# A change to a kernel

A Trainium2 kernel in raw Bass. Each change is traced through the code before it is run; then its result is given, and at the end why.

## The inputs

The reference program's inputs, by name, type and shape:

~~~text
x: float32 [3125, 256]
src: int32 [103125]
dst: int32 [103125]
edge_attr_2: float32 [103125, 2]
edge_type_16: int32 [103125]
L0_gnn_W_forward: float32 [64, 256]
L0_gnn_W_reverse: float32 [64, 256]
L0_gnn_attn_forward: float32 [1, 4, 64]
L1_gnn_W_self: float32 [256, 256]
L1_gnn_W_neigh: float32 [256, 256]
L2_gnn_Wf: float32 [16, 256, 256]
L2_gnn_Wb: float32 [16, 256, 256]
L2_gnn_loop_weight: float32 [256, 256]
L2_gnn_forward_bias: float32 [256]
L2_gnn_backward_bias: float32 [256]
L2_gnn_self_bias: float32 [256]
L3_gnn_W_P_w: float32 [256, 128]
L3_gnn_W_P_b: float32 [128]
L3_gnn_W_pos: float32 [1, 128]
L3_gnn_q1: float32 [128, 128]
L3_gnn_k1: float32 [128, 128]
L3_gnn_v1: float32 [128, 128]
L3_gnn_ln1_s: float32 [128]
L3_gnn_ln1_b: float32 [128]
L3_gnn_q2: float32 [128, 128]
L3_gnn_k2: float32 [128, 128]
L3_gnn_v2: float32 [128, 128]
L3_gnn_ln2_s: float32 [128]
L3_gnn_ln2_b: float32 [128]
L3_gnn_inv_w: float32 [128, 256]
L3_gnn_inv_b: float32 [256]
~~~

## The kernel

This version passes the check below. Parts that the changes do not touch are left out, as marked.

~~~python
from contextlib import ExitStack
import concourse.bass as bass
from concourse import mybir
def gnn_program(nc, x, src, dst, src_real, etype, attr, wf, wr, wft, wrt, attnt, w_self, w_neigh, rel_f, rel_b, loop_w,
                bias_f, bias_b, bias_self, wp, wp_b, w_pos, q1, k1, v1, ln1_s, ln1_b, q2, k2, v2, ln2_s, ln2_b,
                inv_w, inv_b, out, layers=4):
    f32, i32 = mybir.dt.float32, mybir.dt.int32
    ALU, ACT, AX = mybir.AluOpType, mybir.ActivationFunctionType, mybir.AxisListType
    P = 128
    N, C = 3125, 256
    NP = x.shape[0]
    NB = NP // P
# ... lines 13 to 15 left out
    G = 4
    R = 4
    T = -(-(EC + NB) // (G * R)) * G * R
    NG = T // G
    TP = T + 1
    HEADS, F0 = 4, 64
    HEADS_DVE = 2
    ROW0 = F0 + HEADS
# ... lines 24 to 37 left out
    KD, KS = 5, 3
# ... lines 39 to 42 left out
    with ctx:
# ... lines 44 to 48 left out
        def sem(name):
            if name not in sems:
                sems[name] = ctx.enter_context(nc.semaphore(name))
            return sems[name]
        def after(eng, name, value):
            if not (isinstance(value, int) and value <= 0):
                eng.wait_ge(sem(name), value)
# ... lines 56 to 74 left out
        acc = sb("acc", [P, 6600])
# ... lines 76 to 93 left out
        small = sb("small", [P, 3 * 104])
# ... lines 95 to 103 left out
        max0 = sb("max0", [P, R * G * HEADS])
# ... lines 105 to 119 left out
        x3 = x_sb[:, :].rearrange("p (b c) -> p b c", c=C)
# ... lines 121 to 125 left out
        key_i = acc[:, 0:EC].bitcast(i32)
        kb_i = acc[:, EC:2 * EC].bitcast(i32)
        other_i = acc[:, 3 * EC:4 * EC].bitcast(i32)
        etype_i = acc[:, 4 * EC:5 * EC].bitcast(i32)
        prod = acc[:, 5 * EC:6 * EC]
# ... lines 131 to 133 left out
        scratch_gd = [acc[:, i * EC:(i + 1) * EC] for i in (2, 3, 4, 6)]
# ... lines 135 to 142 left out
        node_sc = big1[:, OWN + 3 * T:OWN + 3 * T + NB * 2 * HEADS].rearrange("p (b w a) -> p b w a", w=2, a=HEADS)
        iota_t = slots_s[0:32, 0:T]
        sc0 = att[:, :, :].rearrange("p a b -> p (a b)")[:, 0:R * G * HEADS].rearrange("p (r w) -> p r w", r=R)
        low = small[:, 236:240]
        ranges = small[:, 240:244]
        shift = small[:, 244:248]
        under = small[:, 248:252]
        eps0 = small[:, 252:256]
        raw0 = small[:, 272:272 + G * HEADS]
        next_i = small[0:P - 1, 300:301].bitcast(i32)
        next_f = small[0:P - 1, 301:302]
        falls = small[:, 302:304]
# ... lines 155 to 161 left out
        tab1 = acc[:, 0:5 * 512]
# ... lines 163 to 187 left out
        WP, WP_POS, LN1_S, LN1_B, LN2_S, LN2_B, EPS5, EPS6 = [cols[:, i:i + 1] for i in range(8)]
# ... lines 189 to 196 left out
        def bc(ap, shape):
            return ap.to_broadcast(shape)
# ... lines 199 to 232 left out
        def one_hot(dve, s, slots, words, n, h):
            loc = slots[:, bass.ds(n * (G * words), G * words)].rearrange("p (t w) -> p t w", w=words)[:, :, 2:3]
            nc.vector.tensor_tensor(onehot[:, h, :, :], bc(here[s].unsqueeze(1), [P, G, P]),
                                    bc(loc, [P, G, P]), ALU.is_equal).then_inc(sem(of(s, "tile_onehot")), 1)
# ... lines 237 to 252 left out
        def adder(dve, s, block, n, width, before=None):
            of_tile = tile_blocks(block, n, mybir.EngineType.DVE)
            sums, adds = G // SUMS[s], G // ADDS[s]
            def add(k):
# ... lines 257 to 263 left out
                added = nc.vector.tensor_tensor(acc[:, bass.ds(b * width, width)], acc[:, bass.ds(b * width, width)],
# ... lines 265 to 310 left out
        def dense_act(act, s):
# ... lines 312 to 315 left out
            def body(it, more=True):
# ... lines 317 to 323 left out
                if s == "d0":
                    for j in range(5):
                        after(act, "block_out", first[s] + 5 * it + j + 1)
                        nc.scalar.activation(
                            node_sc[:, bass.ds(5 * it + j, 1), :, :].rearrange("p b w a -> p (b w) a"),
                            ps[:, 2 + j, 0:2 * ROW0].rearrange("p (w c) -> p w c", w=2)[:, :, F0:ROW0], ACT.Copy)\
                            .then_inc(sem("d0_sc"), 1)
                        nc.scalar.activation(tab0[:, bass.ds((5 * it + j) * (2 * ROW0), 2 * ROW0)], ps[:, 2 + j, 0:2 * ROW0],
                                             ACT.Copy).then_inc(sem("block_ev"), 1)
# ... lines 333 to 371 left out
        def sort_keys(dve, link):
# ... lines 373 to 380 left out
            nc.vector.scalar_tensor_tensor(r3_i[:, :, 1], etype_i, float(NP), other_i, ALU.mult, ALU.add)\
# ... lines 382 to 390 left out
        def rank_bin(dve, b, steps):
# ... lines 392 to 397 left out
            nc.vector.scalar_tensor_tensor(scan, scan, base[:, bass.ds(b, 1)], mask, ALU.add, ALU.mult).then_inc(steps, 1)
# ... lines 399 to 408 left out
        def sort_tiles(dve, link):
# ... lines 410 to 412 left out
            link(nc.vector.scalar_tensor_tensor(tend[0:NB, 2:3], tend[0:NB, 0:1], -float(P),
                                                ps[0:NB, 0, COLUMN:COLUMN + 1], ALU.mult, ALU.add))
# ... lines 415 to 419 left out
            link(nc.vector.tensor_scalar(base[:, 0:NB], base[:, 0:NB], float(P), after_tiles - 1.0, ALU.mult, ALU.add))
# ... lines 421 to 426 left out
        def blocks_of_tiles(dve, link):
            dve.wait_ge(sem("sort_blocks"), 2)
            for half in range(2):
                part = slice(half * (T // 2), (half + 1) * (T // 2))
                link(nc.vector.tensor_copy(block_d[0:1, part], ps[0:1, 4 + half, 0:T // 2]))
                link(nc.vector.tensor_scalar(tile_block[:, part], ps[:, 4 + half, 0:T // 2], float(P), None, ALU.mult))
# ... lines 433 to 468 left out
        def pure_chunks(dve, link):
# ... lines 470 to 475 left out
            link(nc.vector.tensor_scalar(mixed, pure, -1.0, 1.0, ALU.mult, ALU.add))
            link(nc.vector.tensor_tensor(bin_c, bin_c, pure, ALU.mult))
            link(nc.vector.tensor_scalar(bin_c, bin_c, -1.0, float(FULL_KEY), ALU.mult, ALU.add))
            link(nc.vector.tensor_scalar(pure, bin_c, float(NB), None, ALU.is_lt))
            link(nc.vector.tensor_tensor_scan(upto, pure, pure, 0.0, ALU.add, ALU.max))
        def mixed_chunks(dve, link):
            link(nc.vector.tensor_tensor(left.rearrange("p (c w) -> p c w", w=CHUNK),
                                         kept[:, 0:SW].rearrange("p (c w) -> p c w", w=CHUNK),
                                         bc(mixed.unsqueeze(2), [P, NCH, CHUNK]), ALU.mult))
        def single_bins(dve, link):
            link(nc.vector.tensor_scalar(single_i, singles.bitcast(i32), KEY_BIT, None, ALU.logical_shift_right))
            link(nc.vector.tensor_copy(bin_s, single_i))
            link(nc.vector.tensor_scalar(bin_s, bin_s, -1.0, float(FULL_KEY), ALU.mult, ALU.add))
        def count_codes(dve, bins, eq, counts, width, link):
            link(nc.vector.tensor_tensor(eq, bc(iota[:, 0:NB].unsqueeze(2), [P, NB, width]),
                                         bc(bins.unsqueeze(1), [P, NB, width]), ALU.is_equal))
            link(nc.vector.tensor_reduce(counts[:, 0:NB], eq, AX.X, ALU.add))
        def code_tables(dve, link):
# ... lines 494 to 502 left out
            link(nc.vector.scalar_tensor_tensor(tab_c[:, 0:NB], base[:, 0:NB], float(P // CHUNK), tab_c[:, 0:NB], ALU.mult, ALU.add))
# ... lines 504 to 507 left out
            link(nc.vector.scalar_tensor_tensor(tab_s[:, 0:NB], base[:, 0:NB], float(P), tab_s[:, 0:NB], ALU.mult, ALU.add))
            link(nc.vector.tensor_copy(cnt[:, 0:NB], ps[:, 5, TOTAL_C:TOTAL_C + NB]))
            link(nc.vector.scalar_tensor_tensor(tab_s[:, 0:NB], cnt[:, 0:NB], float(CHUNK), tab_s[:, 0:NB], ALU.mult, ALU.add))
        def code_rows(dve, bins, eq, table, before, look, pos, junk, to, width, link):
            link(nc.vector.tensor_tensor(eq, eq, bc(table[:, 0:NB].unsqueeze(2), [P, NB, width]), ALU.mult))
            link(nc.vector.tensor_reduce(look, eq.rearrange("p s c -> p c s"), AX.X, ALU.add))
            link(nc.vector.scalar_tensor_tensor(junk, bins, float(NB), to, ALU.is_ge, ALU.mult))
            link(nc.vector.scalar_tensor_tensor(pos, bins, float(NB), before, ALU.is_lt, ALU.mult))
# ... lines 516 to 567 left out
        def all_max_dve(dve, name, out, link):
            dve.sem_inc(sem("all_max"), 1)
            dve.wait_ge(sem("all_max_rows"), ALL_MAX[name])
            link(nc.vector.tensor_reduce(small[0:HEADS, 8:9], ps[0:HEADS, 7, 0:P], AX.X, ALU.max))
            link(nc.vector.tensor_scalar(small[0:HEADS, 16:16 + HEADS], ident[0:HEADS, 0:HEADS], small[0:HEADS, 8:9], None, ALU.mult))
            dve.sem_inc(sem("all_max_diag"), 1)
            dve.wait_ge(sem("all_max_all"), ALL_MAX[name])
            link(nc.vector.tensor_copy(out, ps[:, 7, P:P + HEADS]))
        def all_max_pe(pe, name):
            pe.wait_ge(sem("all_max"), ALL_MAX[name])
            nc.tensor.transpose(ps[0:HEADS, 7, 0:P], small[:, 0:HEADS], ident[:, :]).then_inc(sem("all_max_rows"), 1)
            pe.wait_ge(sem("all_max_diag"), ALL_MAX[name])
            nc.tensor.matmul(ps[:, 7, P:P + HEADS], ones[0:HEADS, :], small[0:HEADS, 16:16 + HEADS], start=True, stop=True)\
                .then_inc(sem("all_max_all"), 1)
        W0 = HEADS * F0 + HEADS
        W0D = W0 + 1
        def e0_act(act, s):
            def reverse(n, h):
                after(act, of(s, "e0_ms"), n - R + 1)
                after(act, of(s, f"rows_ready{h}"), gathered(s, n, h))
                for k in range(G):
                    last = nc.scalar.activation(lin0[:, h, k, :], rows4[:, h, k, ROW0:2 * ROW0], ACT.Copy,
                                                scale=slots_d[:, bass.ds(n * (G * KD) + (k * KD + 4), 1)])
                last.then_inc(sem(of(s, "e0_reverse")), 1)
            def exponents(n, h):
                after(act, of(s, "e0_scores"), n + 1)
                after(act, of(s, "group_sum"), n - R + 1)
                nc.scalar.activation(msgA[:, h, :, HEADS * F0:W0], sc0[:, h, :].rearrange("p (g a) -> p g a", a=HEADS),
                                     ACT.Exp).then_inc(sem(of(s, "e0_p")), 1)
                after(act, of(s, "e0_p"), n + 1)
                for k in range(G):
                    for a in range(HEADS_DVE, HEADS):
                        last = nc.scalar.activation(msgA[:, h, k, a * F0:(a + 1) * F0], ms0[:, h, k, 0:F0], ACT.Copy,
                                                    scale=msgA[:, h, k, HEADS * F0 + a:HEADS * F0 + a + 1])
# ... lines 602 to 608 left out
        def e0_sums(pe, s):
            def body(n, h):
                after(pe, of(s, "e0_weighted"), n + 1)
                after(pe, of(s, "e0_weighted_act"), n + 1)
                sum_group(pe, s, n, h, W0D, lambda k: msgA[:, h, k, 0:W0D])
            return body
        def e0_dve(dve, s):
            def weighted(n, h):
                after(dve, of(s, "e0_p"), n + 1)
                nc.vector.tensor_tensor(
                    msgA[:, h, :, 0:HEADS_DVE * F0].rearrange("p g (a f) -> p g a f", f=F0),
                    bc(ms0[:, h, :, 0:F0].unsqueeze(2), [P, G, HEADS_DVE, F0]),
                    bc(msgA[:, h, :, HEADS * F0:HEADS * F0 + HEADS_DVE].unsqueeze(3), [P, G, HEADS_DVE, F0]),
                    ALU.mult).then_inc(sem(of(s, "e0_weighted")), 1)
            def step(n, h):
                older = not isinstance(n, int) or n > 1
                add = adder(dve, s, block_d, n - 2, W0D) if older else lambda k: None
# ... lines 626 to 630 left out
                nc.vector.tensor_tensor(ms0[:, h, :, :], rows4[:, h, :, 0:ROW0], bc(rec[:, :, 3:4], [P, G, ROW0]), ALU.mult)
# ... lines 632 to 639 left out
                own = ms0[:, h, :, F0:ROW0]
                raw = raw0.rearrange("p (g a) -> p g a", a=HEADS)
                nc.vector.scalar_tensor_tensor(raw, own, 0.2, own, ALU.mult, ALU.max)
                add(1)
                dve.drain()
                nc.vector.tensor_tensor(sc0[:, h, :].rearrange("p (g a) -> p g a", a=HEADS), raw,
                                        bc(shift.unsqueeze(1), [P, G, HEADS]), ALU.subtract).then_inc(sem(of(s, "e0_scores")), 1)
                after(dve, of(s, "group_sum"), n - R + 1)
                places = bc(rec[:, :, 2:3], [P, G, P])
                heres = bc(iota[:, :].unsqueeze(1), [P, G, P])
# ... lines 650 to 656 left out
            def finish():
                weighted(NG - 1, (NG - 1) % R)
                add_group(dve, s, block_d, NG - 2, W0D)
                add_group(dve, s, block_d, NG - 1, W0D)
                dve.wait_ge(sem(of(s, "group_added")), NG)
            return step, finish
        CHUNKS = [(0, 2), (2, 5), (5, 10), (10, 15), (15, 20), (20, 25)]
        CHUNK_OF = [c for c, (a, b) in enumerate(CHUNKS) for _ in range(a, b)]
        STARTS = {a: c for c, (a, b) in enumerate(CHUNKS)}
        LASTS = {b - 1: c for c, (a, b) in enumerate(CHUNKS)}
        STRETCH = {"t2": 0, "t3": 1, "t4": 2}
        NORMED = {"t0": 0, "t1": 1, "t2": 2, "t3": 3, "t4": 4, "t5": 0}
        def tr(s, name):
            return ("t5_" if s == "t5" else "t_") + name
        def per_norm(s, value):
            return NB * NORMED[s] + value
        def per_block(s, value):
            return NB * STRETCH[s] + value
        def per_chunk(s, value):
            return len(CHUNKS) * NORMED[s] + value
        def slots_after(lag):
            steps = []
            for m in range(NB):
                steps.append(max(CHUNKS[CHUNK_OF[m]][1] - 1 + lag, steps[-1] + 1 if steps else 0))
            return {step: m for m, step in enumerate(steps)}
        chain = [0]
        def done(ins):
            chain[0] += 1
            ins.then_inc(sem("vector"), 1)
            return chain[0]
        def link(ins):
            nc.vector.wait_ge(sem("vector"), done(ins))
# ... lines 689 to 714 stand in the diff
                    nc.vector.tensor_tensor(x_of(m), x_of(m), ps[:, out_bank(m), 0:C], ALU.add)
                    left[m] = ps[:, out_bank(m), C:2 * C]
                for r in range(MAXK // 8):
                    work = {m: msg[:, (m % 2 * 2 + r % 2) * C:(m % 2 * 2 + r % 2 + 1) * C] for m in pair}
                    for m in pair:
                        after(dve, "d1_top", last.get(m, 0))
                        dve.nop(nofuse=True)
                        last[m] = step(nc.vector.max(top8[:, m % 2 * 2 + r % 2, :], left[m]))
                    for m in pair:
                        after(dve, "d1_top", last[m])
                        dve.nop(nofuse=True)
                        last[m] = step(nc.vector.match_replace(work[m], top8[:, m % 2 * 2 + r % 2, :], left[m], LOWEST))
                        left[m] = work[m]
                for m in pair:
                    after(dve, "d1_top", last[m])
                    if m // 5 > 1 and m % 5 < 2:
                        after(dve, f"top_stored{m // 5 % 2}", 16 * (m // 10))
                    nc.vector.scalar_tensor_tensor(tab1[:, m % 10 * C:(m % 10 + 1) * C], left[m], LOWEST,
                                                   ps[:, out_bank(m), C:2 * C], ALU.is_equal, ALU.mult).then_inc(sem("block_ev"), 1)
        def top_rows_act(act):
            def turned(m):
# ... lines 736 to 750 stand in the diff
                after(pe, "d1_xt", m - 1)
                for k in range(2):
                    last = nc.tensor.transpose(ps[:, m % 2, k * P:(k + 1) * P], x_of(m)[:, k * P:(k + 1) * P], ident[:, :])
                last.then_inc(sem("d1_turned"), 1)
            def product(m):
                after(pe, "d1_xt", m + 1)
                if m >= OUT_BANKS:
                    after(pe, "block_ev", first["d1"] + m - OUT_BANKS + 1)
                for k in range(2):
                    last = nc.tensor.matmul(ps[:, out_bank(m), :], xts[:, m % 5, k * P:(k + 1) * P], wring[:, 0, k, :],
                                            start=(k == 0), stop=(k == 1))
                last.then_inc(sem("d1_out"), 1)
            for m in range(NB + 1):
                if m < NB:
                    turn(m)
                if m > 0:
                    product(m - 1)
        SLOT2, SLOT3 = slots_after(3), slots_after(2)
        STEPS2, STEPS3 = max(SLOT2) + 4, max(SLOT3) + 4
        def moments_in(store):
            return (store[:, 0:NB * 6].rearrange("p (b w) -> p b w", w=6), store[:, NB * 6:NB * 8].rearrange("p (b w) -> p b w", w=2),
                    store[:, NB * 8:NB * 9], store[:, NB * 9:NB * 10], store[:, NB * 10:NB * 11])
        MOMENTS = {"t0": moments_in(moments), "t1": moments_in(moments), "t2": moments_in(moments), "t3": moments_in(moments), "t4": moments_in(moments), "t5": moments_in(big1)}
        def stats_block(s, m, src):
            stat6, _, _, _, _ = MOMENTS[s]
            return done(nc.vector.bn_stats(stat6[:, m, :], src))
        def mean_block(dve, s, m, stats):
            stat6, mean_var, _, _, _ = MOMENTS[s]
            after(dve, "vector", stats)
            nc.vector.bn_aggr(mean_var[:, m, :], stat6[:, m, :]).then_inc(sem(tr(s, "mean")), 1)
        def root_chunk(act, s, c, eps):
            a, b = CHUNKS[c]
            _, mean_var, std, _, _ = MOMENTS[s]
            after(act, tr(s, "mean"), per_norm(s, b))
            nc.scalar.activation(std[:, a:b], mean_var[:, a:b, 1], ACT.Sqrt, bias=eps).then_inc(sem(tr(s, "root")), 1)
        def scale_chunk(dve, s, c):
            a, b = CHUNKS[c]
            _, mean_var, std, rstd, shifted = MOMENTS[s]
            after(dve, tr(s, "root"), per_chunk(s, c + 1))
            link(nc.vector.reciprocal(rstd[:, a:b], std[:, a:b]))
            nc.vector.scalar_tensor_tensor(shifted[:, a:b], mean_var[:, a:b, 0], -1.0, rstd[:, a:b], ALU.mult, ALU.mult)\
                .then_inc(sem(tr(s, "scale")), 1)
        def norm_block(act, s, m, dst, src):
            _, _, _, rstd, shifted = MOMENTS[s]
            after(act, tr(s, "scale"), per_chunk(s, CHUNK_OF[m] + 1))
            nc.scalar.activation(dst, src, ACT.Identity, bias=shifted[:, m:m + 1], scale=rstd[:, m:m + 1])\
                .then_inc(sem(tr(s, "normed")), 1)
        def x_of(m):
            return x_sb[:, m * C:(m + 1) * C]
# ... lines 800 to 817 left out
                .then_inc(sem(tr(s, "q")), 1)
            after(pe, tr(s, "tabled"), per_block(s, m - 1))
            nc.tensor.matmul(ps[:, KV_BANK[m % 2], 0:2 * D], embt_of(m), weights[:, D:3 * D], start=True, stop=True)\
                .then_inc(sem(tr(s, "kv")), 1)
        def clear_sums(pool, ready):
            pool.wait_ge(sem(ready), NB)
            pool.memset(acc[:, 0:NB * W3], 0.0).then_inc(sem("acc_zero"), 1)
        UNITS = [tuple(range(m, min(m + 2, NB))) for m in range(0, NB, 2)]
        UNIT_AT = {step: UNITS[m // 2] for step, m in SLOT2.items() if m in (UNITS[m // 2][-1],)}
        TURN_BANK = [5, 6, 7]
        def project_out(dve, q, m, s):
            g = m // 5
            slot = (s * (NB // 5) + g) % 2
            after(dve, "pf_mm", NB * q + m + 1)
            if m % 5 == 0:
                if isinstance(q, int):
                    after(dve, f"pf_stored{slot}", 32 * ((q * (NB // 5) + g) // 2))
                else:
                    after(dve, f"pf_stored{slot}", (q - s) * (16 * (NB // 5)) + 32 * ((s * (NB // 5) + g) // 2))
            nc.vector.tensor_tensor(
                projtab[:, slot, m % 5, :].rearrange("p (r c) -> p r c", r=2),
                ps[:, m % 5, :].rearrange("p (r c) -> p r c", r=2),
                bc(bias[:, 1, :].unsqueeze(1), [P, 2, C]), ALU.add).then_inc(sem("pf_ev"), 1)
        def project_in(pe, q, m, s):
            after(pe, "pf_ev", NB * q + m - 4)
            for k in range(2):
                last = nc.tensor.matmul(ps[:, m % 5, :], xt_all[:, k, m * P:(m + 1) * P], wring[:, s, k, :],
                                        start=(k == 0), stop=(k == 1))
            last.then_inc(sem("pf_mm"), 1)
        def relate_dve(dve):
            a1 = acc[:, 0:NB * C].rearrange("p (b w) -> p b w", w=C)
            deg, share = small[:, 128:128 + NB], small[:, 160:160 + NB]
            link(nc.vector.tensor_scalar(share, deg, 1.0, None, ALU.max))
            link(nc.vector.reciprocal(share, share))
            stats = {}
            for s in range(STEPS2):
                if s < NB:
                    nc.vector.scalar_tensor_tensor(x_of(s), a1[:, s, 0:C], share[:, s:s + 1], x_of(s), ALU.mult, ALU.add)\
                        .then_inc(sem("t1_x"), 1)
                if 0 <= s - 1 < NB:
                    after(dve, "t1_x", s)
                    stats[s - 1] = stats_block("t1", s - 1, x_of(s - 1))
                if 0 <= s - 2 < NB:
                    mean_block(dve, "t1", s - 2, stats[s - 2])
                if s - 3 in LASTS:
                    scale_chunk(dve, "t1", LASTS[s - 3])
                for m in UNIT_AT.get(s - 3, ()):
                    project_out(dve, 0, m, 0)
        def relate_act(act):
            def turned(u):
                after(act, "xt_turned", u[-1] + 1)
                nc.scalar.activation(xt_all[:, :, u[0] * P:(u[-1] + 1) * P].rearrange("p k (i n) -> p i k n", n=P),
                                     ps[:, TURN_BANK[u[0] // 2 % 3], 0:len(u) * C].rearrange("p (i k n) -> p i k n", k=2, n=P),
                                     ACT.Copy).then_inc(sem("xt_all"), len(u))
            for s in range(STEPS2):
                if s - 2 in LASTS:
                    root_chunk(act, "t1", LASTS[s - 2], EPS5)
                if s in SLOT2:
                    norm_block(act, "t1", SLOT2[s], x_of(SLOT2[s]), x_of(SLOT2[s]))
                if s - 1 in UNIT_AT:
                    turned(UNIT_AT[s - 1])
        def relate_pe(pe):
            def turn(m):
                after(pe, tr("t1", "normed"), per_norm("t1", m + 1))
                after(pe, "xt_all", m // 2 * 2 - 4)
                for k in range(2):
                    last = nc.tensor.transpose(ps[:, TURN_BANK[m // 2 % 3], (m % 2 * 2 + k) * P:(m % 2 * 2 + k + 1) * P],
                                               x_of(m)[:, k * P:(k + 1) * P], ident[:, :])
# ... lines 886 to 895 left out
        def self_pe(pe, m):
            bank = SELF_BANK
            after(pe, "self_out", m)
            nc.tensor.matmul(ps[:, bank, 0:C], ident[:, :], x_of(m), start=True, stop=False)
# ... lines 900 to 902 left out
        def self_act(act, m):
            after(act, "self_mm", m + 1)
            nc.scalar.activation(x_of(m), ps[:, SELF_BANK, 0:C], ACT.Copy).then_inc(sem("self_out"), 1)
        def groups_then(eng, body, unit):
            ahead = -(-(NB + 2) // R) * R
            for n in range(ahead):
# ... lines 909 to 911 left out
            for n0 in range(ahead, NG - R, R):
# ... lines 913 to 916 left out
        def enter_dve(dve):
            a2 = acc[:, 0:NB * (C + 1)].rearrange("p (b w) -> p b w", w=C + 1)
            share = small[:, 160:160 + NB]
            link(nc.vector.tensor_scalar(share.unsqueeze(2), a2[:, :, C:C + 1], 1.0, None, ALU.max))
            link(nc.vector.reciprocal(share, share))
            stats = {}
# ... lines 923 to 927 left out
            def biased(c):
                after(dve, tr("t2", "x_t"), per_block("t2", 5 * c + 5))
                part = x_sb[:, 5 * c * C:(5 * c + 5) * C].rearrange("p (b w) -> p b w", w=C)
                done(nc.vector.tensor_tensor(part, part, bc(inv_bias.unsqueeze(1), [P, 5, C]), ALU.add))
            for s in range(STEPS2):
                if s < NB:
                    nc.vector.scalar_tensor_tensor(x_of(s), a2[:, s, 0:C], share[:, s:s + 1], x_of(s), ALU.mult, ALU.add)\
                        .then_inc(sem("t2_x"), 1)
                if 0 <= s - 1 < NB:
                    after(dve, "t2_x", s)
                    stats[s - 1] = stats_block("t2", s - 1, x_of(s - 1))
                if 0 <= s - 2 < NB:
                    mean_block(dve, "t2", s - 2, stats[s - 2])
                if s - 3 in LASTS:
                    scale_chunk(dve, "t2", LASTS[s - 3])
# ... lines 943 to 946 left out
        def enter_act(act):
            def turned(m):
                after(act, tr("t2", "x_t"), per_block("t2", m + 1))
                after(act, "t2_p", m - 4)
                nc.scalar.activation(xts[:, m % 5, :], ps[:, XT_BANK[m % 2], 0:C], ACT.Copy).then_inc(sem("t2_xt"), 1)
# ... lines 952 to 956 left out
            for s in range(STEPS2):
                if s - 2 in LASTS:
                    root_chunk(act, "t2", LASTS[s - 2], EPS5)
                if s in SLOT2:
                    norm_block(act, "t2", SLOT2[s], x_of(SLOT2[s]), x_of(SLOT2[s]))
                if s - 1 in SLOT2:
                    turned(SLOT2[s - 1])
# ... lines 964 to 967 left out
        def enter_pe(pe):
            def turn(m):
                after(pe, tr("t2", "normed"), per_norm("t2", m + 1))
                after(pe, "t2_xt", m - 1)
                for k in range(2):
                    last = nc.tensor.transpose(ps[:, XT_BANK[m % 2], k * P:(k + 1) * P], x_of(m)[:, k * P:(k + 1) * P], ident[:, :])
# ... lines 974 to 996 left out
        a3 = acc[:, 0:NB * W3].rearrange("p (b w) -> p b w", w=W3)
        den3 = small[:, 104:104 + NB * H3].rearrange("p (b a) -> p b a", a=H3)
        emb3 = emb.rearrange("p (b d) -> p b d", d=D)
        def shares_chunk(dve, c):
            a, b = CHUNKS[c]
            link(nc.vector.tensor_scalar(den3[:, a:b, :], a3[:, a:b, D:W3], 1e-8, None, ALU.add))
            return done(nc.vector.reciprocal(den3[:, a:b, :], den3[:, a:b, :]))
        def attended_chunk(dve, c, shares):
            a, b = CHUNKS[c]
            agg = a3[:, a:b, 0:D]
            after(dve, "vector", shares)
            link(nc.vector.tensor_tensor(agg.rearrange("p b (a d) -> p b a d", d=HD), agg.rearrange("p b (a d) -> p b a d", d=HD),
                                         bc(den3[:, a:b, :].unsqueeze(3), [P, b - a, H3, HD]), ALU.mult))
            nc.vector.tensor_tensor(emb3[:, a:b, :], emb3[:, a:b, :], agg, ALU.add).then_inc(sem("att_emb"), b - a)
        def between_dve(dve):
# ... lines 1012 to 1015 left out
            def scaled(c):
                part = emb3[:, 5 * c:5 * c + 5, :]
                after(dve, tr(s, "x_t"), per_block(s, 5 * c + 5))
                link(nc.vector.tensor_tensor(part, part, bc(ln1_scale.unsqueeze(1), [P, 5, D]), ALU.mult))
                done(nc.vector.tensor_tensor(part, part, bc(ln1_bias.unsqueeze(1), [P, 5, D]), ALU.add))
            stats, shares = {}, {0: shares_chunk(dve, 0)}
            for n in range(STEPS3 + 2):
                if n in STARTS:
                    if STARTS[n] + 1 < len(CHUNKS):
                        shares[STARTS[n] + 1] = shares_chunk(dve, STARTS[n] + 1)
                    attended_chunk(dve, STARTS[n], shares[STARTS[n]])
                if n < NB:
                    after(dve, "att_emb", NB * (STRETCH[s] - 1) + n + 1)
                    stats[n] = stats_block(s, n, emb_of(n))
                if 0 <= n - 1 < NB:
                    mean_block(dve, s, n - 1, stats[n - 1])
                if n - 2 in LASTS:
                    scale_chunk(dve, s, LASTS[n - 2])
# ... lines 1034 to 1037 left out
        def between_act(act):
            s = "t3"
            def embedded(m):
                after(act, tr(s, "x_t"), per_block(s, m + 1))
                after(act, tr(s, "kv"), per_block(s, m - 4))
                nc.scalar.activation(embt_of(m), ps[:, XT_BANK[m % 2], 0:P], ACT.Identity, bias=LN1_B, scale=LN1_S)\
                    .then_inc(sem(tr(s, "embt")), 1)
            for n in range(STEPS3):
                if n - 1 in LASTS:
                    root_chunk(act, s, LASTS[n - 1], EPS6)
# ... lines 1048 to 1065 left out
        def leave_dve(dve):
            s = "t4"
            stats, shares = {}, {0: shares_chunk(dve, 0)}
            for n in range(LAST_STEPS):
                if n in STARTS:
                    if STARTS[n] + 1 < len(CHUNKS):
                        shares[STARTS[n] + 1] = shares_chunk(dve, STARTS[n] + 1)
                    attended_chunk(dve, STARTS[n], shares[STARTS[n]])
                if n < NB:
                    after(dve, "att_emb", NB * (STRETCH[s] - 1) + n + 1)
                    stats[n] = stats_block(s, n, emb_of(n))
                if 0 <= n - 1 < NB:
                    mean_block(dve, s, n - 1, stats[n - 1])
                if n - 2 in LASTS:
                    scale_chunk(dve, s, LASTS[n - 2])
                if n - 3 in SLOT3:
                    after(dve, "t5_x", SLOT3[n - 3] + 1)
                    stats["x", SLOT3[n - 3]] = stats_block("t5", SLOT3[n - 3], x_of(SLOT3[n - 3]))
                if n - 4 in SLOT3:
                    mean_block(dve, "t5", SLOT3[n - 4], stats["x", SLOT3[n - 4]])
                if n - 5 in SLOT3 and SLOT3[n - 5] in LASTS:
                    scale_chunk(dve, "t5", LASTS[SLOT3[n - 5]])
        def leave_act(act):
            s = "t4"
            def embedded(m):
                after(act, tr(s, "x_t"), per_block(s, m + 1))
                after(act, "t5_y", m - 4)
                nc.scalar.activation(embt_of(m), ps[:, XT_BANK[m % 2], 0:P], ACT.Identity, bias=LN2_B, scale=LN2_S)\
                    .then_inc(sem(tr(s, "embt")), 1)
            def summed(m):
                after(act, "t5_y", m + 1)
                nc.scalar.activation(x_of(m), ps[:, Y_BANK[m % 4], 0:C], ACT.Copy).then_inc(sem("t5_x"), 1)
            done = {}
            for m in range(NB):
                last = OUT_AT[CHUNKS[CHUNK_OF[m]][1] - 1]
                done[max(last + 5, done_last + 1 if m else 0)] = m
                done_last = max(done)
            for n in range(LAST_STEPS):
                if n - 1 in LASTS:
                    root_chunk(act, s, LASTS[n - 1], EPS6)
# ... lines 1106 to 1111 left out
                if n - 4 in SLOT3 and SLOT3[n - 4] in LASTS:
                    root_chunk(act, "t5", LASTS[SLOT3[n - 4]], EPS5)
                if n in done:
                    norm_block(act, "t5", done[n], x_of(done[n]), x_of(done[n]))
        def leave_pe(pe):
            def result(m):
                after(pe, tr("t4", "embt"), per_block("t4", m + 1))
                after(pe, "t5_x", m - 3)
                nc.tensor.matmul(ps[:, Y_BANK[m % 4], 0:C], ident[:, :], x_of(m), start=True, stop=False)
# ... lines 1121 to 1187 left out
        def att_dve(dve, s):
# ... lines 1189 to 1191 left out
            def step(n, h, left):
# ... lines 1193 to 1196 left out
                nc.vector.tensor_tensor(qk3[:, h, :, :], ps[:, 2 + h % 2, :].rearrange("p (g d) -> p g d", d=D),
                                        rows4[:, h, :, 0:D], ALU.mult).then_inc(sem("att_qk"), 1)
# ... lines 1199 to 1214 left out
            def weighted(n, h):
                after(dve, "att_p", start + n + 1)
                nc.vector.tensor_tensor(
                    res3[:, h, :, 0:D].rearrange("p g (a d) -> p g a d", d=HD),
                    rows4[:, h, :, D:2 * D].rearrange("p g (a d) -> p g a d", d=HD),
                    bc(res3[:, h, :, D:W3].unsqueeze(3), [P, G, H3, HD]), ALU.mult).then_inc(sem("att_res"), 1)
# ... lines 1221 to 1228 left out
        def _(sp):
# ... lines 1230 to 1239 left out
            weight(x3, x.rearrange("(b p) c -> p b c", p=P), "x_loaded")
            for k in range(2):
                weight(wring[:, 0, k, 0:F0], wft[k * P:(k + 1) * P, :], "w_loaded")
                weight(wring[:, 0, k, ROW0:ROW0 + F0], wrt[k * P:(k + 1) * P, :], "w_loaded")
            weight(wring[0:F0, 1, 0, 0:C], wf, "w_loaded")
            weight(wring[0:F0, 1, 0, C:2 * C], wr, "w_loaded")
            weight(wring[0:F0, 1, 1, 0:HEADS], attnt, "w_loaded")
# ... lines 1247 to 1330 left out
            if layers > 3:
# ... lines 1332 to 1356 left out
                for c in range(NB // 5):
                    after(sp, tr("t5", "normed"), per_norm("t5", 5 * c + 5))
                    last = min(5 * c + 5, full)
                    sp.dma_start(out[5 * c * P:last * P, :].rearrange("(b p) c -> p b c", p=P), x3[:, 5 * c:last, :])\
# ... lines 1361 to 1364 left out
        def _(pool):
            pool.iota(iota_i[:, :], [[1, P]], base=0, channel_multiplier=0).then_inc(sem("iota"), 1)
            pool.iota(iota_t_i, [[1, T]], base=0, channel_multiplier=0).then_inc(sem("iota"), 1)
            pool.memset(ident[:, :], 0.0).then_inc(sem("consts"), 1)
            pool.memset(tri[:, :], 1.0).then_inc(sem("consts"), 1)
            pool.memset(ones[:, :], 1.0).then_inc(sem("consts"), 1)
            pool.memset(slots_d[:, :], 0.0).then_inc(sem("consts"), 1)
            pool.wait_ge(sem("consts"), 4)
            pool.affine_select(out=ident[:, :], in_=ident[:, :], compare_op=ALU.not_equal, fill=1.0, base=0,
                               pattern=[[-1, P]], channel_multiplier=1).then_inc(sem("consts"), 1)
            pool.affine_select(out=tri[:, :], in_=tri[:, :], compare_op=ALU.is_gt, fill=0.0, base=0,
                               pattern=[[1, P]], channel_multiplier=-1).then_inc(sem("consts"), 1)
            pool.memset(sd3[:, :, 2:3], -1.0).then_inc(sem("fill"), 1)
            pool.iota(ss_i[:, 0:T], [[1 << 12, T]], base=NO_EDGE, channel_multiplier=0).then_inc(sem("fill"), 1)
            pool.wait_ge(sem("gd_known"), 1)
            scattering = nc.gpsimd.value_load(unsorted[0:1, 0:1])
            with pool.If(scattering != 0):
                pool.wait_ge(sem("gd_rows"), 1)
                pool.wait_ge(sem("gd_filled"), 32)
                scatter(pool)
                for h in range(2):
                    pool.wait_ge(sem(f"gd_placed{h}"), 16 * SC_EDGES * (EC // SC_EDGES // 2))
            pool.sem_inc(sem("gd_scattered"), 1)
            pool.wait_ge(sem("attr_ranged"), 1)
            pool.wait_ge(sem("table_stored"), TABLE_STORED["d0"])
            gather_loop(pool, "e0", table0, 2 * ROW0, sd_i, KD, 0, rows_scored(pool, "e0"))
            pool.wait_ge(sem("e0_known"), 1)
            once_more = nc.gpsimd.value_load(again[0:1, 0:1])
            with pool.If(once_more != 0):
                gather_loop(pool, AGAIN, table0, 2 * ROW0, sd_i, KD, 0, rows_scored(pool, AGAIN))
            if layers > 1:
# ... lines 1396 to 1401 stand in the diff
                pool.wait_ge(sem("gs_filled"), 16)
                pool.wait_ge(sem("gs_rows"), 2)
                pool.nop(nofuse=True)
                place_codes(pool)
            if layers > 2:
                for s in range(2):
                    pool.wait_ge(sem(f"pf_stored{s}"), 32 * PAIRS * (NB // 5) // 2)
                gather_loop(pool, "e2f", table2f, C, sd_i, KD, 1, rows_summed(pool, "e2f"))
                for s in range(4):
                    pool.wait_ge(sem(f"pb_stored{s}"), 16 * PAIRS * NB // 4)
                pool.wait_ge(sem("gs_decoded"), 3)
                gather_loop(pool, "e2b", table2b, C, ss_i, KS, 1, rows_summed(pool, "e2b"))
            if layers > 3:
                clear_sums(pool, "t2_x")
                pool.wait_ge(sem("table_stored"), TABLE_STORED["t2"])
                gather_loop(pool, "e3a", table3[0], 2 * D, ss_i, KS, 0, rows_weighted(pool, "e3a"))
                clear_sums(pool, "att_emb")
                pool.wait_ge(sem("table_stored"), TABLE_STORED["t3"])
                gather_loop(pool, "e3b", table3[1], 2 * D, ss_i, KS, 0, rows_weighted(pool, "e3b"))
        @block_.scalar
        def _(act):
            act.wait_ge(sem("w0_scores"), 1)
            for k in range(2):
                nc.scalar.activation(wring[:, 0, k, F0:ROW0], ps[:, 2, k * HEADS:(k + 1) * HEADS], ACT.Copy)
                last = nc.scalar.activation(wring[:, 0, k, ROW0 + F0:2 * ROW0], ps[:, 2, (2 + k) * HEADS:(3 + k) * HEADS], ACT.Copy)
            last.then_inc(sem("w0_done"), 1)
            act.wait_ge(sem("x_loaded"), 16)
# ... lines 1429 to 1438 left out
            if layers > 2:
# ... lines 1440 to 1447 left out
                nc.scalar.activation(w_loop, w_loop, ACT.Copy, scale=2.0).then_inc(sem("loop_twice"), 1)
# ... lines 1449 to 1459 left out
        def _(dve):
# ... lines 1461 to 1463 left out
            nc.vector.memset(EPS5, 1e-5)
# ... lines 1465 to 1488 left out
            link(nc.vector.tensor_reduce(small[:, 0:2], both, AX.X, ALU.max))
            link(nc.vector.tensor_reduce(small[:, 2:4], both, AX.X, ALU.min))
# ... lines 1491 to 1495 left out
            for half in range(2):
                link(nc.vector.tensor_scalar(first_f[:, half * (T // 2):(half + 1) * (T // 2)], ps[0:1, 6 + half, 0:T // 2],
                                             float(-OFF), in_order[:, 0:1], ALU.add, ALU.mult))
            link(nc.vector.scalar_tensor_tensor(first_f, iota_t[0:1, :], float(P), first_f, ALU.mult, ALU.add))
# ... lines 1500 to 1508 left out
            link(nc.vector.tensor_scalar(small[:, 2:4], small[:, 2:4], -1.0, None, ALU.mult))
            all_max_dve(dve, "ranges", ranges, link)
            link(nc.vector.tensor_scalar(low, ranges, -1.0, None, ALU.mult))
# ... lines 1512 to 1514 left out
            part = [small[:, 32 + 100 * w:32 + 100 * w + NB * HEADS].rearrange("p (b a) -> p b a", a=HEADS) for w in range(2)]
            for w in range(2):
                f_or_r = node_sc[:, :, w, :]
                link(nc.vector.tensor_scalar(part[w], f_or_r, ranges[:, w:w + 1], None, ALU.mult))
                link(nc.vector.scalar_tensor_tensor(part[w], f_or_r, low[:, 2 + w:3 + w], part[w], ALU.mult, ALU.max))
            link(nc.vector.tensor_tensor(part[0], part[0], part[1], ALU.add))
            link(nc.vector.tensor_reduce(small[:, 0:HEADS], part[0].rearrange("p b a -> p a b"), AX.X, ALU.max))
            link(nc.vector.scalar_tensor_tensor(small[:, 0:HEADS], small[:, 0:HEADS], 0.2, small[:, 0:HEADS], ALU.mult, ALU.max))
            all_max_dve(dve, "bound", shift, link)
            link(nc.vector.memset(max0[:, :], LOWEST))
            link(nc.vector.memset(acc[:, :], 0.0))
            dve.wait_ge(sem("table_stored"), TABLE_STORED["d0"])
            link(nc.vector.memset(msgA[:, :, :, W0:W0D], 1.0))
            step, finish = e0_dve(dve, "e0")
            groups(dve, step)
            finish()
            link(nc.vector.tensor_reduce(small[:, 0:HEADS], max0[:, :].rearrange("p (g a) -> p a g", a=HEADS), AX.X, ALU.max))
            all_max_dve(dve, "top", under, link)
            link(nc.vector.tensor_reduce(small[:, 8:9], under, AX.X, ALU.min))
            link(nc.vector.tensor_scalar(again[0:1, 0:1], small[0:1, 8:9], -FAR, None, ALU.is_lt))
            dve.sem_inc(sem("e0_known"), 1)
            once_more = nc.vector.value_load(again[0:1, 0:1])
            with dve.If(once_more != 0):
                nc.vector.memset(acc[:, :], 0.0).then_inc(sem("again_ready"), 1)
                nc.vector.tensor_tensor(shift, shift, under, ALU.add).then_inc(sem("again_ready"), 1)
                dve.wait_ge(sem("again_ready"), 2)
                nc.vector.memset(under, 0.0).then_inc(sem("again_ready"), 1)
                dve.wait_ge(sem("again_ready"), 3)
                step, finish = e0_dve(dve, AGAIN)
                groups(dve, step)
                finish()
            dve.sem_inc(sem("e0_under"), 1)
            dve.sem_inc(sem("e0_done"), 1)
            a0 = acc[:, 0:NB * W0D].rearrange("p (b w) -> p b w", w=W0D)
            den = small[:, 128:128 + NB * HEADS].rearrange("p (b a) -> p b a", a=HEADS)
# ... lines 1550 to 1562 stand in the diff
                for h in range(2):
                    dve.wait_ge(sem(f"top_stored{h}"), TOP_STORED[h])
                link(nc.vector.memset(acc[:, :], 0.0))
                pack_codes(dve, link)
                def plain(n):
                    return None
                def group(n, h, begin=plain, end=plain):
                    next_one_hot(dve, "e1", slots_d, KD, n + AHEAD)
                    add = adder(dve, "e1", block_d, n, C)
                    begin(n)
                    for k in range(G - 1):
                        add(k)
                    end(n)
                    add(G - 1)
                for n in range(AHEAD):
                    next_one_hot(dve, "e1", slots_d, KD, n)
                for n in range(R):
                    group(n, n)
                for i in range(SORT_IT):
                    for h in range(R):
                        if h < 3:
                            group(i * R + (R + h), h, lambda n: top_of(dve, h), lambda n: less_top(dve, h))
                        else:
                            group(i * R + (R + h), h)
                            dve.drain()
                            nc.vector.tensor_copy(kept[:, bass.ds(i * 24, 24)].rearrange("p (r w) -> p r w", r=3), top8[:, 0:3, :])
                n = R * (SORT_IT + 1)
                dve.drain()
# ... lines 1591 to 1609 left out
                link(nc.vector.scalar_tensor_tensor(cnt[:, 0:NB], cnt_c[:, 0:NB], float(CHUNK), cnt_s[:, 0:NB], ALU.mult, ALU.add))
# ... lines 1611 to 1639 left out
            def mean_add(a, dg):
                link(nc.vector.tensor_scalar(small[:, 160:160 + NB], dg, 1.0, None, ALU.max))
                link(nc.vector.reciprocal(small[:, 160:160 + NB], small[:, 160:160 + NB]))
                link(nc.vector.tensor_tensor(a, a, bc(small[:, 160:160 + NB].unsqueeze(2), [P, NB, C]), ALU.mult))
                link(nc.vector.tensor_tensor(x3, x3, a, ALU.add))
            if layers > 2:
# ... lines 1646 to 1655 left out
                link(nc.vector.memset(acc[:, :], 0.0))
# ... lines 1657 to 1667 left out
                nc.vector.scalar_tensor_tensor(ss3_i[:, 0:T, 1], type_i, float(NP), node_i, ALU.mult, ALU.add)\
# ... lines 1669 to 1671 left out
                def pb_out(m, q):
                    after(dve, "pb_mm", m * PAIRS + q + 1)
                    after(dve, f"pb_stored{q % 4}", m * (16 * PAIRS // 4) + 16 * (q // 4))
                    nc.vector.tensor_tensor(
                        pb_ring[:, q % 4, :].rearrange("p (r c) -> p r c", r=2),
                        ps[:, 4 + q % 4, :].rearrange("p (r c) -> p r c", r=2),
                        bc(bias[:, 1, :].unsqueeze(1), [P, 2, C]), ALU.add).then_inc(sem("pb_ev"), 1)
# ... lines 1679 to 1685 left out
                mean_add(acc[:, 0:NB * C].rearrange("p (b w) -> p b w", w=C), deg)
                link(nc.vector.memset(acc[:, :], 0.0))
# ... lines 1688 to 1706 left out
        def _(pe):
            pe.wait_ge(sem("consts"), 6)
            pe.wait_ge(sem("w_loaded"), W_LOADED["d0"])
            for d in range(2):
                for k in range(2):
                    last = nc.tensor.matmul(ps[:, 2, (2 * d + k) * HEADS:(2 * d + k + 1) * HEADS],
                                            wring[0:F0, 1, 0, d * C + k * P:d * C + (k + 1) * P],
                                            wring[0:F0, 1, 1, 0:HEADS], start=True, stop=True)
# ... lines 1715 to 1717 left out
            pe.wait_ge(sem("block_ev"), first["d0"] + NB)
# ... lines 1719 to 1837 left out
~~~

## The check

Each version is built for the chip and then run in the instruction-level simulator with its race detector on. The run must end, and the outputs must be finite and agree with the reference within bounds. A version can fail by a data race, a semaphore race, a deadlock, NaN or inf, wrong values, a read of memory that it has not written, or a refusal by the build. The simulator fills memory that was never written with NaN and refuses most reads of bytes that still belong to an earlier tile.

## Change 1, to the kernel above

~~~diff
--- before.py
+++ after.py
@@ -689,26 +689,41 @@
         OUT_BANKS = 6
         def out_bank(m):
             return 2 + m % OUT_BANKS
-        def first_norm_dve(dve, o0, den, link):
+        def first_add_pool(pool):
+            a0 = acc[:, 0:NB * W0D].rearrange("p (b w) -> p b w", w=W0D)
+            den = small[:, 128:128 + NB * HEADS].rearrange("p (b a) -> p b a", a=HEADS)
+            pool.wait_ge(sem("e0_den"), 1)
             for c, (a, b) in enumerate(CHUNKS):
-                part, x_part = o0[:, a:b, :], x3[:, a:b, :]
-                link(nc.vector.tensor_tensor(part.rearrange("p b (a f) -> p b a f", f=F0), part.rearrange("p b (a f) -> p b a f", f=F0),
-                                             bc(den[:, a:b, :].unsqueeze(3), [P, b - a, HEADS, F0]), ALU.mult))
-                link(nc.vector.tensor_tensor(x_part, x_part, part, ALU.add))
-                stats = [stats_block("t0", m, x_of(m)) for m in range(a, b)]
-                if c > 0:
-                    scale_chunk(dve, "t0", c - 1)
-                for m in range(a, b):
-                    mean_block(dve, "t0", m, stats[m - a])
-            scale_chunk(dve, "t0", len(CHUNKS) - 1)
+                part = a0[:, a:b, 0:HEADS * F0]
+                by_head = part.rearrange("p b (a f) -> p b a f", f=F0)
+                nc.gpsimd.tensor_tensor(by_head, by_head, bc(den[:, a:b, :].unsqueeze(3), [P, b - a, HEADS, F0]), ALU.mult)\
+                    .then_inc(sem("e0_share"), 1)
+                pool.wait_ge(sem("e0_share"), c + 1)
+                nc.gpsimd.tensor_tensor(x3[:, a:b, :], x3[:, a:b, :], part, ALU.add).then_inc(sem("e0_x"), 1)
+        def first_stats_dve(dve, c):
+            a, b = CHUNKS[c]
+            after(dve, "e0_x", c + 1)
+            stats = [stats_block("t0", m, x_of(m)) for m in range(a, b)]
+            for m in range(a, b):
+                mean_block(dve, "t0", m, stats[m - a])
         def top_rows_dve(dve):
+            def scale(dve, c):
+                scale_chunk(dve, "t0", c)
             ops = [0]
             def step(ins):
                 ins.then_inc(sem("d1_top"), 1)
                 ops[0] += 1
                 return ops[0]
+            first_stats_dve(dve, 0)
+            first_stats_dve(dve, 1)
+            scale_chunk(dve, "t0", 0)
+            scale_chunk(dve, "t0", 1)
+            beside = {2: [(first_stats_dve, 2), (scale, 2)], 4: [(first_stats_dve, 3)], 6: [(scale, 3)], 8: [(first_stats_dve, 4)],
+                      10: [(scale, 4)], 12: [(first_stats_dve, 5)], 14: [(scale, 5)]}
             for i in range(0, NB, 2):
                 pair = range(i, min(i + 2, NB))
+                for part, c in beside.get(i, ()):
+                    part(dve, c)
                 left, last = {}, {}
                 for m in pair:
                     after(dve, "d1_out", m + 1)
@@ -736,15 +751,16 @@
                 after(act, "d1_turned", m + 1)
                 after(act, "d1_out", m - 4)
                 nc.scalar.activation(xts[:, m % 5, :], ps[:, m % 2, 0:C], ACT.Copy).then_inc(sem("d1_xt"), 1)
-            ahead = {1: (0, 1), 2: (2, 3), 3: (4,)}
+            root_chunk(act, "t0", 0, EPS5)
+            root_chunk(act, "t0", 1, EPS5)
+            ahead = {1: range(0, 2), 2: range(2, 6), 3: range(6, 10), 4: range(10, 14), 5: range(14, NB)}
             for c, (a, b) in enumerate(CHUNKS):
-                root_chunk(act, "t0", c, EPS5)
+                if c > 1:
+                    root_chunk(act, "t0", c, EPS5)
                 for m in range(a, b):
                     norm_block(act, "t0", m, x_of(m), x_of(m))
                 for m in ahead.get(c, ()):
                     turned(m)
-            for m in range(5, NB):
-                turned(m)
         def top_rows_pe(pe):
             def turn(m):
                 after(pe, tr("t0", "normed"), per_norm("t0", m + 1))
@@ -1396,6 +1412,7 @@
                 pool.wait_ge(sem("e0_done"), 1)
                 pool.iota(to_c, [[P, NCH]], base=TRASH_C // CHUNK, channel_multiplier=1).then_inc(sem("gs_trash"), 1)
                 pool.iota(to_s, [[P, NSG]], base=TRASH_S, channel_multiplier=1).then_inc(sem("gs_trash"), 1)
+                first_add_pool(pool)
                 for h in range(2):
                     pool.wait_ge(sem(f"top_stored{h}"), TOP_STORED[h])
                 gather_loop(pool, "e1", table1, C, sd_i, KD, 0, rows_summed(pool, "e1"))
@@ -1550,13 +1567,12 @@
             dve.wait_ge(sem("e0_eps"), 1)
             link(nc.vector.tensor_scalar(eps0, eps0, 1e-10, None, ALU.mult))
             link(nc.vector.tensor_tensor(den, a0[:, :, HEADS * F0:W0], bc(eps0.unsqueeze(1), [P, NB, HEADS]), ALU.add))
-            link(nc.vector.reciprocal(den, den))
-            o0 = a0[:, :, 0:HEADS * F0]
-            first_norm_dve(dve, o0, den, link)
-            deg = small[:, 128:128 + NB]
-            link(nc.vector.tensor_copy(deg.unsqueeze(2), a0[:, :, W0:W0D]))
+            nc.vector.reciprocal(den, den).then_inc(sem("e0_den"), 1)
             if layers > 1:
                 top_rows_dve(dve)
+                after(dve, "e0_x", len(CHUNKS))
+                deg = small[:, 128:128 + NB]
+                link(nc.vector.tensor_copy(deg.unsqueeze(2), a0[:, :, W0:W0D]))
                 dve.wait_ge(sem("block_ev"), first["d1"] + NB)
                 nc.vector.memset(rows[:, :, C:C + 1], 1.0).then_inc(sem("ones_col"), 1)
                 link(nc.vector.tensor_copy(here_sum, iota[:, :]))
~~~

### Trace

1. The hunks in order.
   - `first_norm_dve` goes. `first_add_pool` on Pool multiplies `a0` in `acc` by `den` (`small[:, 128:228]`) and adds it into `x3`, using `e0_den`, `e0_share` and `e0_x`.
   - `first_stats_dve` is new, and `top_rows_dve` interleaves statistics and scaling through `beside`.
   - `top_rows_act` changes where `root_chunk` and `turned` stand.
   - The Pool block calls `first_add_pool` after the two iotas.
   - The main DVE block gives the reciprocal `e0_den`, and the `deg` copy from `a0[:, :, W0:W0D]` moves behind `top_rows_dve` and `after(dve, "e0_x", len(CHUNKS))`.

2. Legality of the Pool operands. `acc`, `small` and `x_sb` are SBUF, and no PSUM operand appears, so the Trainium skill's rule in "PSUM — Partial Sum Buffer" that GpSimd cannot touch PSUM is respected. Shapes agree: chunk 2 is [P, 5, 4, 64] against den [P, 5, 4] broadcast.

3. Pool ordering. The den add is linked, and the reciprocal increments `e0_den`. Pool waits for 1, multiplies chunk 0, waits `e0_share` 1, then adds and increments `e0_x`. Chunk 5 waits `e0_share` 6. Each increment is preceded by a wait on the last one, so `e0_share` is exact. `e0_x` may have adds outstanding one after another. Pool alone increments it, and each next add sits behind a multiply that is waited for. This closes.

4. Does the statistics order deadlock? DVE first needs `e0_x` 1 and 2, then roots 0 and 1. ACT issues both roots first, waiting for means 2 and 5. ACT norms 0..4 and, at c = 1, turns 0 and 1. Pair (0, 1) needs `d1_out` 2, for which `turned(0)` and `turned(1)` suffice.
   - ACT root 2 waits for mean 10. DVE supplies it at i = 2, after pair (0, 1). ACT then norms 5..9 and turns 2..5, serving pairs at i = 2 and 4.
   - Root 3 needs `first_stats_dve(3)` at i = 4, after pair (2, 3), which is served. `scale` 3 at i = 6 follows pair (4, 5), also served.
   - Root 4 needs i = 8, after pair (6, 7), with turns 6..9 issued. Root 5 needs i = 12, after pair (10, 11), with turns 10..13 issued; `scale` 5 at i = 14 follows pair (12, 13), covered too.
   - PE `product(13)` needs 8 block evacuations, and `turned(13)` needs `d1_turned` 14, hence `normed` 14, reached in chunk 3 (10..14). No cycle.

5. Does `tab1` get written while Pool still reads `acc`? `tab1 = acc[:, 0:2560]`, and the write for m covers columns 256(m%10) to 256(m%10)+255. `W0D` = 4·64+4+1 = 261, so block b of `a0` covers 261b to 261b+260.
   - m = 0 and 1 touch columns 0..511, in blocks 0 and 1, and `e0_x` 2 has been waited for.
   - m = 2 upward follow `e0_x` 3, so blocks 0..9 are finished; m = 9 ends at 2559, inside block 9 (2349..2609).
   - m = 10 and later reuse the same columns. The writes are safe against Pool.

6. In-place x. `bn_stats` reads x after `e0_x`, ACT normalises after mean, root and scale, and DVE's `x_of(m)` add follows `d1_out`, which follows the normalisation. Means wait on `vector` for their statistics. Scaling keeps its link. Closed.

7. Does the moved `deg` copy clash with `den`? `deg` is `small[:, 128:153]`, within den's 100 columns. The wait for `e0_x` 6 means every Pool multiply is finished, so the write is ordered.

8. What does the moved copy read? Column 261b+260 for b = 0..24: 260, 521, 782, 1043, 1304, ... 2348 for b = 8, then 2609 for b = 9. `tab1` covers 0..2559, and all 25 trips of `top_rows_dve` write it. So columns for b = 0..8 no longer hold the edge counts: 260 lies in the slot of m = 1, 11, 21, and 1043 in the slot of m = 4, 14, 24 (1024..1279). Before the change the copy came ahead of the first write. Blocks 0..8 now get top-row entries as degree.

9. Is the copy even ordered with those writes? The last write is m = 24, `nc.vector.scalar_tensor_tensor(tab1[:, ...]...).then_inc(sem("block_ev"), 1)`, over columns 1024..1279. The instructions after it on DVE are `after(dve, "e0_x", 6)`, already met, and the copy, reading column 1043. The wait `dve.wait_ge(sem("block_ev"), first["d1"] + NB)` stands after the copy. `link` waits only after its instruction, and no drain stands between. The Trainium skill, "VectorE: DVE Perf Modes", says the pipeline flush does not make a same-engine read after write safe without a semaphore. The code elsewhere links or drains such pairs, as in `after(dve, "t1_x", s)` before `bn_stats`. So column 1043 is read while its writer is unordered, on every schedule.

10. Use of `deg`. `relate_dve` takes `share` from `small[:, 128:128 + NB]`, as maximum with 1 and reciprocal. No printed line rewrites it, and e1 accumulates width `C` with no count column. The wrong degrees would scale nine blocks wrongly, a finite error in the output. The omitted lines 1646 to 1667 do not show a rewrite.

11. Weighing. Two faults rest on one moved line: the unordered read of column 1043 after m = 24's write, and the overwritten counts in blocks 0..8. The first is met by the race detector as the copy runs, before any output is compared; the second would show as wrong values if same-engine order were accepted. The forecast is a data race, with wrong values behind it.

Verdict before the run: it fails with a data race (chance of passing: 3 in 100).

### Result

The version failed with a data race.

~~~text
RaceCondition: Single-core race (core 0)
READ(acc) without proper synchronization with prior op WRITE(acc) which is DVE instruction #2963, but this READ is only synchronized with DVE instructions through #2962.
Prior Instruction I-66830 : DVE TensorScalarPtr wait:S[d1_top]>=200 out=[dt.float32@acc_set+1024:[[6600, 128], [1, 256]]] in=[dt.float32@msg_set+256:[[4224, 128], [1, 256]], -340282346638528860000000000000000000000, dt.float32@ps_set+1280:[[4096, 128], [1, 256]]] op0=AluOpType.is_equal reverse0=False op1=AluOpType.mult reverse1=False apply_transpose=False is_tensor_scalar_addr=False is_scalar_tensor_tensor=True is_tensor_tensor_scan=False negate_second_output=False  update:S[block_ev]++1
Current Instruction I-66832 : DVE TensorCopy wait:S[e0_x]>=6 out=[dt.float32@small_set+128:[[312, 128], [1, 25]]] in=[dt.float32@acc_set+260:[[6600, 128], [261, 25]]]  update:S[vector]++1
~~~

## Trying a fix

Steps 8 and 9 found this: instruction I-66832 reads `acc` at 260, step 261, after I-66830 wrote at 1024 for m = 24. A wait would leave wrong counts; the copy must precede `tab1` writes, yet follow `e0_x` 3, since `deg` covers den of blocks 0 to 6.

~~~diff
--- before.py
+++ after.py
@@ -719,4 +719,7 @@
             scale_chunk(dve, "t0", 0)
             scale_chunk(dve, "t0", 1)
+            after(dve, "e0_x", 3)
+            a0 = acc[:, 0:NB * W0D].rearrange("p (b w) -> p b w", w=W0D)
+            link(nc.vector.tensor_copy(small[:, 128:128 + NB].unsqueeze(2), a0[:, :, W0:W0D]))
             beside = {2: [(first_stats_dve, 2), (scale, 2)], 4: [(first_stats_dve, 3)], 6: [(scale, 3)], 8: [(first_stats_dve, 4)],
                       10: [(scale, 4)], 12: [(first_stats_dve, 5)], 14: [(scale, 5)]}
@@ -1571,7 +1574,5 @@
             if layers > 1:
                 top_rows_dve(dve)
-                after(dve, "e0_x", len(CHUNKS))
                 deg = small[:, 128:128 + NB]
-                link(nc.vector.tensor_copy(deg.unsqueeze(2), a0[:, :, W0:W0D]))
                 dve.wait_ge(sem("block_ev"), first["d1"] + NB)
                 nc.vector.memset(rows[:, :, C:C + 1], 1.0).then_inc(sem("ones_col"), 1)
~~~

The linked copy now finishes before any `tab1` write. Pool writes only the first 256 columns of each block, so the counts are intact. After `e0_x` 3 Pool reads den only from column 168, beyond `deg`, which ends at 152. The wait needs Pool alone, so it adds no cycle. The `vector` count grows through `link` in emission order. A later fault that the race hid, likely in left-out lines, remains the main risk. Chance of passing: 88 in 100.

The patched version passed the check.

The pass confirms that the counts copied before `top_rows_dve`'s writes stand; the patched version was not run on a chip. The patch cures the fault. It gives up one overlap: DVE's first pair no longer overlaps Pool's chunk 2. "yet follow `e0_x` 3" is stricter than needed: only the Pool multiplies read `den`, so `e0_share` 3 would already order the write of `deg`. Columns clear of `den`, with every later view of `deg` moved too, would need no such wait.

## Why change 1 failed

The rule is the message's: a read needs its writer's completion, not its place in the queue. The skill page on VectorE's perf modes agrees that the pipeline flush after a DVE instruction does not by itself make a same-engine read after write safe. Before the change the linked copy stood ahead of `top_rows_dve`, so it had finished before the first write to `tab1`. A chip would be harmed regardless: by the code, nine count columns already hold top-row entries (not run).

The trace in hindsight. The forecast was right, and step 9 decided it. Step 8's overwritten counts are a second true fault, which no run showed alone; the patched version lacks it too, since its copy comes before every `tab1` write. One detail in step 8 is false: "all 25 trips of `top_rows_dve` write it". The loop `range(0, NB, 2)` makes 13 trips, which issue 25 writes; the column arithmetic is unaffected. Step 10 leaned on left-out lines for the absence of a rewrite before `relate_dve`; the passing run is consistent with that. Its "No printed line rewrites it" is too wide: the printed `shares_chunk` writes `den3`, which starts at column 104 of `small` and reaches column 128, though for the later attention layers. The patched version keeps the Pool adds and the `beside` order, which settles for the simulator the doubts closed in steps 3 to 6.

To carry over. When a read of a buffer is moved behind a stretch that reuses that buffer under another view, compute the columns both touch, then check whether the data still stands there and whether a wait covers the last write.
